# A change to a kernel

A Trainium2 kernel in raw Bass. Each change is traced through the code before it is run; then its result is given, and at the end why.

## The inputs

From the reference program:

~~~python
kernel_name = 'mk_gnn_preln_d4_gnn_r8_098d6d'
~~~

The reference program's inputs, by name, type and shape:

~~~text
x: float32 [6250, 64]
src: int32 [200000]
dst: int32 [200000]
edge_attr_32: float32 [200000, 32]
edge_attr_64: float32 [200000, 64]
edge_weight: float32 [200000]
L0_gnn_u: float32 [16, 1]
L0_gnn_W1: float32 [97, 128]
L0_gnn_b1: float32 [128]
L0_gnn_W2: float32 [128, 64]
L0_gnn_b2: float32 [64]
L1_gnn_W: float32 [128, 64]
L1_gnn_b: float32 [64]
L2_gnn_eps: float32 [1]
L3_gnn_w_msg: float32 [2, 128, 192]
L3_gnn_b_msg: float32 [2, 128]
L3_gnn_w_ih: float32 [2, 192, 128]
L3_gnn_w_hh: float32 [2, 192, 64]
L3_gnn_b_ih: float32 [2, 192]
L3_gnn_b_hh: float32 [2, 192]
~~~

## The kernel

This version passes the check below. Parts that the changes do not touch are left out, as marked.

~~~python
from contextlib import ExitStack
import concourse.bass as bass
from concourse import mybir
from concourse.alu_op_type import AluOpType as ALU
F32 = mybir.dt.float32
BF16 = mybir.dt.bfloat16
FP16 = mybir.dt.float16
I32 = mybir.dt.int32
ACT = mybir.ActivationFunctionType
AX_X = mybir.AxisListType.X
PE, DVE, ACTE = mybir.EngineType.PE, mybir.EngineType.DVE, mybir.EngineType.Activation
SPE = mybir.EngineType.SP
P = 128
N = 6250
E = 200000
EP = 125
NT = E // EP
D = 64
DA = 32
HID = 128
HI = -(-N // P)
W = 8
KEYW = HI * W
NWIN = 800
WGRP = 3
SLAB_W = 40
NSLAB = NWIN // SLAB_W
SLAB = SLAB_W * W
NPAD = NWIN * W
NB = NPAD // P
HGRP = 16
TPAD = NT + WGRP
RU = 16
RG = RU // 2
WT = NWIN * RU // NT
QUAD = 4
NG = NT // RG
ROW = DA + 3
TB = -(-NT // P)
# ... lines 40 to 45 stand in the diff
    made = 0
    def __init__(self, nc, turn=""):
        super().__init__()
        self.nc, self.turn = nc, turn
    def sb(self, name, shape, dt):
        return self.enter_context(self.nc.sbuf_tensor(name + self.turn, shape, dt))
    def ps(self, name, shape, dt=F32):
        return self.enter_context(self.nc.psum_tensor(name + self.turn, shape, dt))
    def sem(self, name):
        Scope.made += 1
        handle = self.nc.alloc_semaphore(f"{name}_{Scope.made}")
        self.spent.append(handle)
        return handle
    def block(self):
        return self.enter_context(self.nc.Block())
class Serial:
    def __init__(self, eng, sem):
        self.eng, self.sem, self.n = eng, sem, 0
    def __call__(self, ins):
        self.n += 1
        ins.then_inc(self.sem, 1)
        self.eng.wait_ge(self.sem, self.n)
def clear_spent(nc):
    nc.clear_and_free_semaphores(Scope.spent)
    Scope.spent.clear()
    nc.all_engine_barrier()
def two_parts(queue, out, in_, sem):
    queue.dma_start(out[0:112], in_[0:112]).then_inc(sem, 16)
    queue.dma_start(out[112:EP], in_[112:EP]).then_inc(sem, 16)
def prepare_keys(nc, g, src, dst, edge_weight):
    with Scope(nc) as s:
        raw_i = s.sb("raw_i", [EP, 2, NT], I32)
        raw_w = s.sb("raw_w", [EP, NT], F32)
        part_i = s.sb("part_i", [EP, NT], I32)
        tile_i = s.sb("tile_i", [P, 2, TB, EP], I32)
        tile_f = s.sb("tile_f", [P, 2, TB, EP], F32)
        key_i = s.sb("key_i", [EP, 4, NT], I32)
        count_i = s.sb("count_i", [P, NWIN], I32)
        turned = s.ps("turned", [P, 8, 512])
        loaded = s.sem("loaded")
        consts = s.sem("consts")
        dve_step = s.sem("dve_step")
        tiles_float = s.sem("tiles_float")
        turned_ready = s.sem("turned_ready")
        turned_used = s.sem("turned_used")
        block = s.block()
        @block.sync
        def _(sp):
            sp.dma_start(raw_i[:, 0, :], src.rearrange("(p j) -> p j", p=EP)).then_inc(loaded, 16)
            sp.dma_start(raw_i[:, 1, :], dst.rearrange("(p j) -> p j", p=EP)).then_inc(loaded, 16)
            sp.dma_start(raw_w[:, :], edge_weight.rearrange("(p j) -> p j", p=EP)).then_inc(loaded, 16)
        @block.scalar
        def _(act):
            for n, x in enumerate((src, dst)):
                rows = x.rearrange("(t e) -> t e", e=EP)
                full = (TB - 1) * P
                act.dma_start(tile_i[:, n, 0:TB - 1, :],
                              rows[0:full, :].rearrange("(b t) e -> t b e", t=P)).then_inc(loaded, 16)
                act.dma_start(tile_i[0:TLAST, n, TB - 1, :], rows[full:NT, :]).then_inc(loaded, 16)
        @block.gpsimd
        def _(pool):
            pool.iota(count_i[:, :], pattern=[[1, NWIN]], base=0, channel_multiplier=0).then_inc(consts, 1)
            pool.iota(g["rowid_i"][:, :], pattern=[[0, 1]], base=0, channel_multiplier=1).then_inc(consts, 1)
# ... lines 109 to 111 left out
            pool.wait_ge(consts, 5)
            pool.affine_select(out=g["ident"][:, :], in_=g["ident"][:, :], compare_op=ALU.not_equal, fill=1.0,
                               base=0, pattern=[[-1, P]], channel_multiplier=1).then_inc(consts, 1)
            pool.affine_select(out=g["below"][:, :], in_=g["below"][:, :], compare_op=ALU.is_gt, fill=0.0,
                               base=0, pattern=[[1, P]], channel_multiplier=-1).then_inc(consts, 1)
            pool.tensor_copy(g["iota"][:, :], count_i[:, 0:512]).then_inc(consts, 1)
            pool.tensor_copy(g["rowid"][:, :], g["rowid_i"][:, :]).then_inc(consts, 1)
            pool.memset(g["mkeys"][:, NT:TPAD], -1.0).then_inc(consts, 1)
            pool.memset(g["lo_tiles"][:, NT:TPAD], 0.0).then_inc(consts, 1)
        @block.tensor
        def _(pe):
            pe.wait_ge(tiles_float, 4)
            pe.wait_ge(consts, 11)
            for n in range(2):
                for b in range(TB):
                    rows = P if b < TB - 1 else TLAST
                    last = nc.tensor.transpose(turned[0:EP, 4 * n + b // 4, (b % 4) * P:(b % 4) * P + rows],
                                               tile_f[0:rows, n, b, :], g["ident"][0:rows, 0:rows])
                last.then_inc(turned_ready, 1)
        @block.vector
        def _(dve):
            step = Serial(dve, dve_step)
            dve.wait_ge(loaded, 7 * 16)
            for n in range(2):
                nc.vector.tensor_copy(tile_f[:, n, 0:TB - 1, :], tile_i[:, n, 0:TB - 1, :]).then_inc(tiles_float, 1)
                nc.vector.tensor_copy(tile_f[0:TLAST, n, TB - 1, :],
                                      tile_i[0:TLAST, n, TB - 1, :]).then_inc(tiles_float, 1)
            dve.wait_ge(consts, 11)
            nc.vector.memset(g["zerob"][:, :], 0.0).then_inc(dve_step, 1)
            nc.vector.tensor_copy(g["identb"][:, :], g["ident"][:, :]).then_inc(dve_step, 1)
            nc.vector.tensor_copy(g["belowb"][:, :], g["below"][:, :]).then_inc(dve_step, 1)
            nc.vector.tensor_scalar(g["winbase"][:, :], count_i[:, :], 512.0, None, ALU.mult).then_inc(dve_step, 1)
            nc.vector.tensor_copy(g["sdw"][:, :, 0], raw_i[:, 0, :]).then_inc(dve_step, 1)
            nc.vector.tensor_copy(g["sdw"][:, :, 1], raw_i[:, 1, :]).then_inc(dve_step, 1)
            nc.vector.tensor_copy(g["sdw"][:, :, 2], raw_w[:, :]).then_inc(dve_step, 1)
            step.n = 7
            step(nc.vector.tensor_single_scalar(part_i[:, :], raw_i[:, 0, :], P - 1, ALU.bitwise_and))
            step(nc.vector.tensor_copy(g["lo"][:, 0:NT], part_i[:, :]))
            step(nc.vector.tensor_single_scalar(part_i[:, :], raw_i[:, 0, :], 7, ALU.arith_shift_right))
            step(nc.vector.tensor_copy(g["hi"][:, 0:NT], part_i[:, :]))
            step(nc.vector.memset(g["lo"][:, NT:NT + RG], 0.0))
            step(nc.vector.memset(g["hi"][:, NT:NT + RG], 0.0))
            step(nc.vector.tensor_copy(g["iota_rg"][:, :, :], g["iota"][:, 0:P].unsqueeze(2).broadcast_to([P, P, RG])))
            dve.wait_ge(tiles_float, 4)
            for op, c in ((ALU.min, 0), (ALU.max, 1)):
                step(nc.vector.tensor_reduce(g["span"][:, c, 0:TB - 1], tile_f[:, 1, 0:TB - 1, :], AX_X, op))
                step(nc.vector.tensor_reduce(g["span"][0:TLAST, c, TB - 1:TB], tile_f[0:TLAST, 1, TB - 1:TB, :],
                                             AX_X, op))
            for n in range(2):
                dve.wait_ge(turned_ready, n + 1)
                flat = turned[0:EP, 4 * n:4 * n + 4, :].rearrange("p a b -> p (a b)")
                if n:
                    step(nc.vector.tensor_copy(g["dkey"][:, 0:NT], flat[:, 0:NT]))
                step(nc.vector.tensor_copy(key_i[:, n, :], flat[:, 0:NT]))
            s_i, d_i, u_i, v_i = (key_i[:, n, :] for n in range(4))
            step(nc.vector.tensor_single_scalar(u_i, d_i, 3, ALU.arith_shift_right))
            step(nc.vector.tensor_single_scalar(v_i, d_i, W - 1, ALU.bitwise_and))
            step(nc.vector.tensor_single_scalar(d_i, s_i, 7, ALU.arith_shift_right))
# ... lines 170 to 176 stand in the diff
    nc.vector.tensor_tensor(out_lo, g["iota_rg"][0:EP, :, :], keys(g["lo"], P), ALU.is_equal)
    return nc.vector.tensor_tensor(out_hi, g["iota_rg"][0:EP, 0:HI, :], keys(g["hi"], HI), ALU.is_equal)
def count_sources(nc, g):
    with Scope(nc) as s:
        oh_lo = s.sb("hist_lo", [EP, 2, P, RG], BF16)
        oh_hi = s.sb("hist_hi", [EP, 2, HI, RG], BF16)
        totals = s.sb("totals", [P, HI], F32)
        upto = s.sb("upto", [P, HI], F32)
        zeros = s.sb("zeros", [P, HI], F32)
        hist = s.ps("hist", [P, HI])
        sums = s.ps("sums", [P, 2, HI])
        oh_ready = s.sem("oh_ready")
        oh_used = s.sem("oh_used")
        sums_ready = s.sem("sums_ready")
        dve_step = s.sem("dve_step")
        block = s.block()
        @block.vector
        def _(dve):
            step = Serial(dve, dve_step)
            step(nc.vector.memset(zeros[:, :], 0.0))
            with dve.Fori(0, NG // 2) as i:
                for h in range(2):
                    dve.wait_ge(oh_used, 2 * i + h + 1)
                    one_hots(nc, g, oh_lo[:, h], oh_hi[:, h], 2 * i + h).then_inc(oh_ready, 1)
            dve.wait_ge(oh_used, NG + 2)
            step(nc.vector.tensor_copy(g["out_deg"][:, 0:HI], hist[:, :]))
            step(nc.vector.memset(g["out_deg"][:, HI:NB], 0.0))
            dve.wait_ge(sums_ready, 1)
            step(nc.vector.tensor_copy(totals[:, :], sums[:, 1, :]))
            step(nc.vector.tensor_tensor_scan(upto[:, :], totals[:, :], zeros[:, :], 0.0, ALU.add, ALU.add))
            step(nc.vector.tensor_tensor(upto[:, :], upto[:, :], totals[:, :], ALU.subtract))
            step(nc.vector.tensor_tensor(g["start"][:, 0:HI], sums[:, 0, :], upto[:, :], ALU.add))
        @block.tensor
        def _(pe):
            pe.sem_inc(oh_used, 2)
            nc.tensor.matmul(hist[:, :], g["zerob"][:, 0:P], g["zerob"][:, 0:HI], start=True, stop=True)
            with pe.Fori(0, NG // 2) as i:
                for h in range(2):
                    pe.wait_ge(oh_ready, 2 * i + h + 1)
                    for u in range(RG):
                        last = nc.tensor.matmul(hist[:, :], oh_lo[:, h, :, u], oh_hi[:, h, :, u], start=False,
                                                stop=True, skip_group_check=True)
                    last.then_inc(oh_used, 1)
            pe.wait_ge(dve_step, 2)
            nc.tensor.matmul(sums[:, 0, :], g["below"][:, :], g["out_deg"][:, 0:HI], start=True, stop=True)
            nc.tensor.matmul(sums[:, 1, :], g["ones"][:, :], g["out_deg"][:, 0:HI], start=True,
                             stop=True).then_inc(sums_ready, 1)
def rank_and_build(nc, g, edge_attr_32, sorted_rows, slabs):
    with Scope(nc) as s:
        oh_lo = s.sb("oh_lo", [EP, 2, P, RG], BF16)
        oh_hi = s.sb("oh_hi", [EP, 2, HI, RG], BF16)
        lo_rows_b = s.sb("lo_rows_b", [P, 2, 2, QUAD, EP], BF16)
        lo_rows_f = s.sb("lo_rows_f", [P, 2, 2, QUAD, EP], F32)
        earlier = s.sb("earlier", [EP, 2, 2, QUAD, EP], BF16)
        counts = s.sb("counts", [P, 2, HI], F32)
        picked = s.sb("picked", [EP, 2, RG, HI], BF16)
        place = s.sb("place", [EP, 2, RG], F32)
        place_i = s.sb("place_i", [EP, 2, RG], I32)
        attr = s.sb("attr", [EP, 2, RG, DA], F32)
# ... lines 236 to 242 stand in the diff
        same0 = s.ps("same0", [EP, QUAD * EP])
        same1 = s.ps("same1", [EP, QUAD * EP])
        count_rows = [s.ps(f"count_rows{b}", [EP, 2, HI]) for b in range(2)]
        running = s.ps("running", [P, HI])
        oh_ready = s.sem("oh_ready")
        turned_ready = s.sem("turned_ready")
        lo_rows_ready = s.sem("lo_rows_ready")
        same_ready = s.sem("same_ready")
        earlier_ready = s.sem("earlier_ready")
        counts_ready = s.sem("counts_ready")
        count_rows_ready = s.sem("count_rows_ready")
        updated = s.sem("updated")
        placed = s.sem("placed")
        places_ready = s.sem("places_ready")
        rows_ready = s.sem("rows_ready")
        attr0 = s.sem("attr0")
        attr1 = s.sem("attr1")
        scattered0 = s.sem("scattered0")
# ... lines 261 to 266 stand in the diff
        slab_free = s.sem("slab_free")
        stored = [s.sem(f"slab_stored{b}") for b in range(2)]
        block = s.block()
        same = (same0, same1)
        MOST = NWIN * NT
        RING = 2 * SLAB_W // WT
        attr_in, scattered = (attr0, attr1), (scattered0, scattered1)
        attrs = edge_attr_32.rearrange("(p j) c -> p (j c)", p=EP)
        ALL = 16 * RG
        @block.sync
        def _(sp):
            sp.sem_inc(slab_free, RING)
            with sp.Fori(0, NG // 2 // RING) as r:
                for k in range(2):
                    with sp.Fori(0, RING // 2) as m:
                        i = r * RING + k * (RING // 2) + m
                        for h in range(2):
                            sp.wait_ge(rows_ready, 2 * i + h + 1)
                            sp.dma_start(attr[:, h].rearrange("p j c -> p (j c)"),
                                         attrs[:, bass.ds((2 * i + h) * RG * DA, RG * DA)]).then_inc(attr_in[h], 16)
                    n = r * 2 + k
                    sp.wait_ge(copied, n * SLAB_W + SLAB_W + 2)
                    sp.dma_start(slabs[bass.ds(n, 1), :, :].rearrange("a p (h c) -> p (a h) c", c=SLAB),
                                 slab[:, :, k * SLAB:(k + 1) * SLAB]).then_inc(stored[k], 16)
                    sp.wait_ge(stored[k], r * 16 + 16)
                    sp.sem_inc(slab_free, RING // 2)
        @block.gpsimd
        def _(pool):
            with pool.Fori(0, NG // 2) as i:
                for h in range(2):
                    pool.wait_ge(places_ready, 2 * i + h + 1)
                    pool.wait_ge(rows_ready, 2 * i + h + 3)
                    pool.sem_inc(pool_turns, 1)
                    for u in range(RG):
                        pool.indirect_dma_start(sorted_rows[:, :],
                                                bass.IndirectOffsetOnAxis(ap=place_i[:, h, u:u + 1], axis=0),
                                                rows[:, h, u, :], None).then_inc(scattered[h], 16)
            for h in range(2):
                pool.wait_ge(scattered[h], ALL * NG // 2)
        @block.vector
        def _(dve):
            def lo_hi(n, h):
                one_hots(nc, g, oh_lo[:, h], oh_hi[:, h], n).then_inc(oh_ready, 1)
            def mask(n, h):
                for q in range(2):
                    dve.wait_ge(same_ready, 2 * n + q + 1)
                    nc.vector.tensor_tensor(earlier[:, h, q], same[q][:, :].rearrange("p (u e) -> p u e", u=QUAD),
                                            g["belowb"][0:EP, 0:EP].unsqueeze(1).broadcast_to([EP, QUAD, EP]),
                                            ALU.mult).then_inc(earlier_ready, 1)
            def pick(n, h, u):
                if u % 2 == 0:
                    dve.wait_ge(count_rows_ready, n * RG + u + 3)
                nc.vector.tensor_tensor_reduce(out=picked[:, h, u, :], in0=count_rows[u // 2 % 2][:, u % 2, :],
# ... lines 320 to 341 stand in the diff
            mask(0, 0)
            def turn(i, first):
                before, offset = load_ranges(nc, g["win_table"], DVE, i * WT, WT, MOST)
                for h in range(2):
                    n = 2 * i + h
                    dve.wait_ge(count_rows_ready, n * RG + 1)
                    dve.wait_ge(placed, n * RG + 4)
                    lo_hi(n + 1, 1 - h)
                    for u in range(RG):
                        if u % 2 == 0:
                            window(i, (h * RG + u) // 2, before, offset)
                        pick(n, h, u)
                        if u == 5:
                            mask(n + 1, 1 - h)
                    dve.wait_ge(placed, n * RG + RG + 4)
                    if not first:
                        dve.wait_ge(scattered[h], ALL * i)
                    nc.vector.tensor_copy(place_i[:, h, :], place[:, h, :]).then_inc(places_ready, 1)
            turn(0, True)
            with dve.Fori(1, NG // 2) as i:
                turn(i, False)
        @block.scalar
        def _(act):
            act.sem_inc(rows_ready, 2)
            def lo_rows(n, h, q):
                act.wait_ge(turned_ready, n + 1)
                nc.scalar.copy(lo_rows_b[:, h, q], turned[:, q, :, 0:EP])
                nc.scalar.copy(lo_rows_f[:, h, q], turned[:, q, :, 0:EP]).then_inc(lo_rows_ready, 1)
            def window(k, j, before):
                act.wait_ge(used, before[j + 1] + 2)
                nc.scalar.copy(slab[:, :, bass.ds(k * (WT * W) + j * W, W)], part[j % 2][:, :, :]
                               ).then_inc(copied, 1)
            nc.scalar.copy(counts[:, 0, :], g["start"][:, 0:HI]).then_inc(counts_ready, 1)
            for q in range(2):
                lo_rows(0, 0, q)
            def turn(i, k, first):
                before, _ = load_ranges(nc, g["win_table"], ACTE, i * WT, WT, MOST)
                act.wait_ge(slab_free, i + 1)
                for h in range(2):
                    n = 2 * i + h
                    for u in range(RG):
                        act.wait_ge(updated, n * RG + u + 1)
                        nc.scalar.copy(counts[:, (u + 1) % 2, :], running[:, :]).then_inc(counts_ready, 1)
                        if u in (1, 3):
                            lo_rows(n + 1, 1 - h, u // 2)
                        if u == 5:
                            act.wait_ge(attr_in[h], 16 * (i + 1))
                            if not first:
                                act.wait_ge(scattered[h], ALL * i)
                            nc.scalar.copy(rows[:, h, :, 0:DA], attr[:, h])
                            nc.scalar.copy(rows[:, h, :, DA:ROW],
                                           g["sdw"][:, bass.ds(n * RG, RG), :]).then_inc(rows_ready, 1)
                        if u % 2 and h * RG + u > 1:
                            window(k, (h * RG + u) // 2 - 1, before)
                window(k, WT - 1, before)
            turn(0, 0, True)
            with act.Fori(1, RING) as k:
                turn(k, k, False)
            with act.Fori(1, NG // 2 // RING) as r:
                with act.Fori(0, RING) as k:
                    turn(r * RING + k, k, False)
        @block.tensor
        def _(pe):
            pe.sem_inc(count_rows_ready, 1)
            def turn(n, h):
                pe.wait_ge(oh_ready, n + 1)
                for q in range(2):
                    for u in range(QUAD):
                        last = nc.tensor.transpose(turned[:, q, u, 0:EP],
                                                   oh_lo[:, h, :, q * QUAD + u], g["identb"][0:EP, 0:EP])
                last.then_inc(turned_ready, 1)
            def compare(n, h):
                for q in range(2):
                    pe.wait_ge(lo_rows_ready, 2 * n + q + 1)
                    for u in range(QUAD):
                        x = lo_rows_b[:, h, q, u, :]
                        last = nc.tensor.matmul(same[q][:, u * EP:(u + 1) * EP], x, x, start=True, stop=True)
                    last.then_inc(same_ready, 1)
            def chain(n, h, u):
                q, v = divmod(u, QUAD)
                if v == 0:
                    pe.wait_ge(earlier_ready, 2 * n + q + 1)
                pe.wait_ge(counts_ready, n * RG + u + 1)
                nc.tensor.matmul(running[:, :], oh_lo[:, h, :, u], oh_hi[:, h, :, u], start=False, stop=True,
                                 skip_group_check=True).then_inc(updated, 1)
                if u % 2 == 0:
                    pe.wait_ge(placed, n * RG + u + 2)
                out = count_rows[u // 2 % 2][:, u % 2, :]
                nc.tensor.matmul(out, lo_rows_f[:, h, q, v, :], counts[:, u % 2, :], start=True, stop=False)
                nc.tensor.matmul(out, earlier[:, h, q, v, :], oh_hi[:, h, :, u], start=False,
                                 stop=True).then_inc(count_rows_ready, 1)
            def window(i, j, before):
                out = part[j % 2][:, :, :].rearrange("p a b -> p (a b)")
                pe.wait_ge(copied, i * WT + j + 1)
                nc.tensor.matmul(out, g["zerob"][0:EP, 0:P], g["zerob"][0:EP, 0:KEYW], start=True, stop=True)
                with pe.Fori(before[j], before[j + 1]) as v:
                    slot = v & 1
# ... lines 439 to 445 stand in the diff
            pe.sem_inc(copied, 2)
            nc.tensor.matmul(running[:, :], g["ident"][:, :], g["start"][:, 0:HI], start=True, stop=True)
            turn(0, 0)
            compare(0, 0)
            with pe.Fori(0, NG // 2) as i:
                before, _ = load_ranges(nc, g["win_table"], PE, i * WT, WT, MOST)
                for h in range(2):
                    n = 2 * i + h
                    turn(n + 1, 1 - h)
                    for u in range(RG):
                        if u == 5:
                            compare(n + 1, 1 - h)
                        chain(n, h, u)
                        if u % 2:
                            window(i, (h * RG + u) // 2, before)
def scan_sorted(nc, g, sorted_rows, scanned, carries):
    J = 160
    STEPS = NT // J
    with Scope(nc) as s:
        rows = [s.sb(f"scan_rows{b}", [EP, J, ROW], F32) for b in range(2)]
        out = [s.sb(f"scan_out{b}", [EP, J, 2 * DA], F32) for b in range(2)]
        cap = s.sb("cap", [EP, J], F32)
        differs = s.sb("differs", [EP, J], F32)
        last_key = s.sb("last_key", [EP, 1], F32)
        carry = s.sb("carry", [EP, 2 * DA], F32)
        state = s.sb("state", [2 * DA, EP], F32)
        turned_carry = s.sb("turned_carry", [2 * DA, EP], F32)
        key_row = s.sb("key_row", [2 * DA, EP], F32)
        keep = s.sb("keep", [2 * DA, EP], F32)
        keep_cap = s.sb("keep_cap", [DA, EP], F32)
        carry_in = s.sb("carry_in", [EP, 2 * DA], F32)
        ps_carry = s.ps("ps_carry", [2 * DA, EP])
        ps_key = s.ps("ps_key", [2 * DA, EP])
        ps_in = s.ps("ps_in", [EP, 2 * DA])
        rows_in = [s.sem(f"rows_in{b}") for b in range(2)]
        rows_out = [s.sem(f"rows_out{b}") for b in range(2)]
        dve_step = s.sem("dve_step")
        scans_done = s.sem("scans_done")
        pe_done = s.sem("pe_done")
        shifted = s.sem("shifted")
        carried = s.sem("carried")
        block = s.block()
        src_v = sorted_rows[:, :].rearrange("(p j) c -> p j c", p=EP)
        dst_v = scanned[:, :].rearrange("(p j) c -> p j c", p=EP)
        @block.sync
        def _(sp):
            for k in range(STEPS):
                if k >= 2:
                    sp.wait_ge(scans_done, k - 1)
                two_parts(sp, rows[k % 2][:, :, :], src_v[:, k * J:(k + 1) * J, :], rows_in[k % 2])
        @block.scalar
        def _(act):
            for k in range(STEPS):
                act.wait_ge(scans_done, k + 1)
                two_parts(act, dst_v[:, k * J:(k + 1) * J, :], out[k % 2][:, :, :], rows_out[k % 2])
            act.wait_ge(carried, 1)
            act.dma_start(carries[:, :], carry_in[:, :]).then_inc(rows_out[0], 16)
            act.wait_ge(rows_out[0], 16 * (STEPS + 1))
            act.wait_ge(rows_out[1], 16 * STEPS)
        @block.vector
        def _(dve):
# ... lines 507 to 509 left out
            for k in range(STEPS):
# ... lines 511 to 514 left out
                nc.vector.tensor_tensor(same[:, 0:1], src_c[:, 0:1], last_key[:, :], ALU.is_equal)
                step(nc.vector.tensor_tensor(same[:, 1:J], src_c[:, 1:J], src_c[:, 0:J - 1], ALU.is_equal))
# ... lines 517 to 523 left out
                for f in range(DA):
                    nc.vector.tensor_tensor_scan(ok[:, :, f], cap[:, :], rk[:, :, f], carry[:, f:f + 1],
                                                 ALU.min, ALU.max)
                    last = nc.vector.tensor_tensor_scan(ok[:, :, DA + f], same, rk[:, :, f],
                                                        carry[:, DA + f:DA + f + 1], ALU.mult, ALU.add)
                last.then_inc(scans_done, 1)
# ... lines 530 to 535 left out
            step(nc.vector.tensor_tensor(keep[:, 1:EP], key_row[:, 1:EP], key_row[:, 0:EP - 1], ALU.is_equal))
# ... lines 537 to 547 left out
        def _(pe):
            pe.wait_ge(dve_step, 2 + 4 * STEPS)
            nc.tensor.matmul(ps_key[:, :], last_key[:, :].broadcast_to([EP, 2 * DA]), g["ident"][0:EP, 0:EP],
# ... lines 551 to 554 left out
def locate_runs(nc, g):
    with Scope(nc) as s:
# ... lines 557 to 564 left out
        def _(dve):
# ... lines 566 to 577 left out
            step(nc.vector.tensor_tensor(part[:, :], part[:, :], test[:, :], ALU.subtract))
# ... lines 579 to 582 left out
def gather_runs(nc, pool, g, scanned, carries, ends, carry_in, sem):
    for b in range(HI):
        pool.indirect_dma_start(ends[:, b, :], None, scanned[:, :],
                                bass.IndirectOffsetOnAxis(ap=g["end_i"][:, b:b + 1], axis=0)).then_inc(sem, 16)
        pool.indirect_dma_start(carry_in[:, b, :], None, carries[:, :],
                                bass.IndirectOffsetOnAxis(ap=g["end_part_i"][:, b:b + 1], axis=0)
                                ).then_inc(sem, 16)
def find_ranges(nc, g, scratch):
    Q = KB + 1
    ROWLEN = Q * P
    with Scope(nc) as s:
# ... lines 594 to 619 left out
        def _(pool):
            pool.iota(count_i[:, :], pattern=[[1, NT]], base=0, channel_multiplier=0).then_inc(consts, 1)
            pool.memset(zero[:, :], 0.0).then_inc(consts, 1)
        @block.tensor
        def _(pe):
            for c in range(2):
                for b in range(TB):
                    rows = P if b < TB - 1 else TLAST
                    last = nc.tensor.matmul(spread[:, 4 * c + b // 4, (b % 4) * P:(b % 4) * P + rows],
                                            g["span"][0:rows, c, b:b + 1].broadcast_to([rows, P]),
                                            g["ident"][0:rows, 0:rows], start=True, stop=True)
            last.then_inc(spread_ready, 1)
            pe.wait_ge(ends_ready, 1)
            for c in range(2):
                last = nc.tensor.transpose(spread[0:Q, 0, c * P:(c + 1) * P], ends[:, c, :], g["ident"][:, :])
            last.then_inc(turned_ready, 1)
        @block.vector
        def _(dve):
# ... lines 638 to 669 left out
            step(nc.vector.tensor_scalar(steps[:, win], steps[:, win], float(WGRP - 1), 683.0, ALU.add, ALU.mult))
# ... lines 671 to 678 left out
            for part, n, size, table in ((win, NWIN, WGRP, g["win_table"]), (blk, NB, HGRP, g["blk_table"])):
# ... lines 680 to 682 left out
                step(nc.vector.tensor_tensor(cum[:, part], cum[:, part], steps[:, part], ALU.subtract))
                step(nc.vector.scalar_tensor_tensor(table[:, 1:2 * n + 1:2], cum[:, part], float(size), left[:, part],
                                                    ALU.mult, ALU.subtract))
        @block.sync
        def _(sp):
# ... lines 688 to 690 left out
            sp.dma_start(row[:, :, :], scratch[:, :, :].rearrange("c q p -> c (q p)").unsqueeze(0)).then_inc(stored, 16)
def load_ranges(nc, table, engine, first, count, most):
    _, v = nc.values_load_multi_w_load_instructions(table[0:1, bass.ds(first * 2, 2 * count + 2)], engines=[engine],
                                                    min_val=0, max_val=most, skip_runtime_bounds_check_because=RANGES)
    return [x & ((1 << 20) - 1) for x in v[0::2]], v[1::2]
def split_three(step, nc, out, rest, x):
    step(nc.vector.memset(out[:, :, 3 * D:3 * D + 1], 1.0))
    step(nc.vector.tensor_copy(out[:, :, 0:D], x))
    step(nc.vector.tensor_tensor(rest, x, out[:, :, 0:D], ALU.subtract))
    step(nc.vector.tensor_copy(out[:, :, D:2 * D], rest))
    step(nc.vector.tensor_tensor(rest, rest, out[:, :, D:2 * D], ALU.subtract))
    step(nc.vector.tensor_copy(out[:, :, 2 * D:3 * D], rest))
def sum_over_sources(nc, turn, slabs, parts, first_two, third):
    PH = 7
    PIECES = HI // PH
    with Scope(nc, turn) as s:
# ... lines 707 to 715 left out
        def _(sp):
            with sp.Fori(0, NSLAB) as n:
                for k in range(PIECES):
                    sp.wait_ge(piece_used, n * PIECES + k + 1)
                    sp.dma_start(piece[k][:, :, :].rearrange("p a b -> p (a b)"),
                                 slabs[bass.ds(n, 1), :, k * PH * SLAB:(k + 1) * PH * SLAB]
                                 .rearrange("a p c -> p (a c)")).then_inc(piece_in[k], 16)
        @block.tensor
        def _(pe):
# ... lines 725 to 727 left out
            with pe.Fori(0, NSLAB // 2) as i:
                for b in range(2):
                    pe.wait_ge(copied2, i * 2 + b + 1)
                    pe.wait_ge(copied1, i * 2 + b + 1)
                    for k in range(PIECES):
                        pe.wait_ge(piece_in[k], (i * 2 + b) * 16 + 16)
                        for j in range(PH):
# ... lines 735 to 737 left out
                            last = nc.tensor.matmul(sum1[b][:, :], parts[:, hb, 2 * D:3 * D + 1], piece[k][:, j, :], **ends)
                        last.then_inc(piece_used, 1)
        @block.scalar
        def _(act):
            with act.Fori(0, NSLAB // 2) as i:
                for b in range(2):
                    act.wait_ge(piece_used, (i * 2 + b + 2) * PIECES)
                    nc.scalar.copy(first_two[:, bass.ds((i * 2 + b) * SLAB, SLAB)], sum2[b][:, :]).then_inc(copied2, 1)
        @block.vector
        def _(dve):
            with dve.Fori(0, NSLAB // 2) as i:
                for b in range(2):
                    dve.wait_ge(piece_used, (i * 2 + b + 2) * PIECES)
                    nc.vector.tensor_copy(third[:, bass.ds((i * 2 + b) * SLAB, SLAB)], sum1[b][:, :]
                                          ).then_inc(copied1, 1)
def wide(x, width=D):
    return x.unsqueeze(2).broadcast_to([P, x.shape[1], width])
def layer_norm_relu(step, nc, act_sqrt, g, out, tmp, col):
# ... lines 756 to 759 left out
    step(nc.vector.tensor_tensor(out[:, :, :], x, wide(mean), ALU.subtract))
# ... lines 761 to 766 left out
def edge_statistics_layer(nc, g, scanned, carries, x_in, u, w1, b1, w2, b2):
    NF = 3 * DA
    with Scope(nc) as s:
# ... lines 770 to 801 left out
        def _(sp):
            sp.dma_start(w1_sb[:, :], w1[0:NF, :]).then_inc(loaded, 16)
            sp.dma_start(w1_u[:, :], w1[NF:NF + 1, :].rearrange("a h -> h a")).then_inc(loaded, 16)
            sp.dma_start(u_col[:, :], u[0:1, 0:1].broadcast_to([HID, 1])).then_inc(loaded, 16)
            sp.dma_start(bias[:, :], b1.unsqueeze(1)).then_inc(loaded, 16)
            sp.dma_start(w2_sb[:, :], w2).then_inc(loaded, 16)
            sp.dma_start(b2_row[:, :], b2.unsqueeze(0).broadcast_to([P, D])).then_inc(loaded, 16)
# ... lines 809 to 815 left out
        def _(dve):
# ... lines 817 to 824 left out
            step(nc.vector.tensor_tensor(x[:, :, :], x[:, :, :], b2_row[:, :].unsqueeze(1).broadcast_to([P, HI, D]),
# ... lines 826 to 852 left out
        def _(pe):
            pe.wait_ge(feats_ready, 1)
            for c in range(CH):
# ... lines 856 to 858 left out
                for a in range(n):
                    last = nc.tensor.transpose(turned[c % 2][:, a, :], feats[:, 4 * c + a, :], g["ident"][:, :])
                last.then_inc(turned_ready, 1)
# ... lines 862 to 866 left out
            for c in range(OC):
# ... lines 868 to 871 left out
                for a in range(n):
                    b = 8 * c + a
                    last = nc.tensor.matmul(ps_out[c % 2][:, a, :], hidden[:, b * P:(b + 1) * P], w2_sb[:, :],
                                            start=True, stop=True)
                last.then_inc(out_ready, 1)
def kept(nc, ctx, g):
    for name, shape, dt in (
        ("ident", [P, P], F32), ("identb", [P, P], BF16), ("below", [P, P], F32), ("belowb", [P, P], BF16),
        ("ones", [P, P], F32), ("zerob", [P, 512], BF16), ("iota", [P, 512], FP16), ("rowid", [P, 1], F32),
# ... lines 881 to 888 left out
def kept_to_rank(nc, ctx, g):
    for name, shape, dt in (("winbase", [P, NWIN], F32), ("mkeys", [EP, TPAD], F32), ("lo_tiles", [EP, TPAD], BF16),
                            ("sdw", [EP, NT, 3], F32), ("lo", [EP, NT + RG], FP16), ("hi", [EP, NT + RG], FP16),
                            ("iota_rg", [P, P, RG], FP16)):
# ... lines 893 to 923 left out
def convolution_layer(nc, g, slabs, w, b):
    CH = -(-HI // 4)
    with Scope(nc) as keep:
# ... lines 927 to 933 left out
        with Scope(nc) as s:
# ... lines 935 to 957 left out
            def _(sp):
# ... lines 959 to 964 left out
                sp.dma_start(b_row[:, :], b.unsqueeze(0).broadcast_to([P, D])).then_inc(loaded, 16)
            @block.tensor
            def _(pe):
                def turn(c):
                    if c >= 2:
                        pe.wait_ge(turned_copied, c - 1)
                    for a in range(min(4, HI - 4 * c)):
                        last = nc.tensor.transpose(turned[c % 2][:, a * P:(a + 1) * P], h[:, 4 * c + a, :],
                                                   g["ident"][:, :])
                    last.then_inc(turned_ready, 1)
                turn(0)
                pe.wait_ge(loaded, 6 * 16)
                for c in range(CH):
# ... lines 978 to 982 left out
                    for a in range(min(4, HI - 4 * c)):
# ... lines 984 to 988 left out
                        last = nc.tensor.matmul(summed[c % 2][:, a, :], third[:, nodes], w_b1[:, :],
                                                start=False, stop=True)
                    last.then_inc(ready, 1)
# ... lines 992 to 1007 left out
            def _(dve):
# ... lines 1009 to 1014 left out
                step(nc.vector.tensor_tensor(x[:, :, :], x[:, :, :], b_row[:, :].unsqueeze(1).broadcast_to([P, HI, D]),
# ... lines 1016 to 1032 left out
def scan_messages(nc, g, table, scanned, carries, edge_attr_64):
    MOST = NB * NT
    HALF = HGRP // 2
    J = NT // NB
    STEPS = NT // J
    with Scope(nc) as s:
# ... lines 1039 to 1046 left out
        keys = s.sb("block_keys", [EP, HGRP], F32)
        hot = s.sb("block_hot", [EP, HGRP, P], F32)
        base = s.sb("block_base", [P, NB], F32)
# ... lines 1050 to 1066 left out
        keys_ready = s.sem("keys_ready")
        made = s.sem("made")
# ... lines 1069 to 1074 left out
        def _(pool):
            pool.sem_inc(scans_done, 2)
            pool.sem_inc(index_used, 2)
            with pool.Fori(0, STEPS // 2) as i:
                for b in range(2):
# ... lines 1080 to 1082 left out
                    for j in range(J):
                        pool.indirect_dma_start(got[b][:, j, :], None, table[:, :],
                                                bass.IndirectOffsetOnAxis(ap=index[b][:, j:j + 1], axis=0)
                                                ).then_inc(gathered[b], 16)
        @block.scalar
        def _(act):
            with act.Fori(0, STEPS // 2) as i:
                before, _ = load_ranges(nc, g["blk_table"], ACTE, i * 2, 2, MOST)
                for b in range(2):
                    act.wait_ge(index_used, 2 * i + b + 1)
                    nc.scalar.copy(index[b][:, :], g["dst_sorted"][:, bass.ds((2 * i + b) * J, J)]
                                   ).then_inc(index_ready, 1)
                    act.wait_ge(used, before[b + 1] * HGRP + HGRP)
                    nc.scalar.copy(g["attr_sum"][:, bass.ds((i * 2 + b) * (D + 1), D + 1)], total[b][:, :]
                                   ).then_inc(copied, 1)
        @block.vector
        def _(dve):
            for b in range(2):
                nc.vector.memset(attr[b][:, :, D:D + 1], 1.0).then_inc(consts, 1)
            nc.vector.tensor_copy(iota_f[:, :], g["iota"][:, 0:P]).then_inc(consts, 1)
            nc.vector.tensor_scalar(base[:, :], g["iota"][:, 0:NB], float(P), None, ALU.mult).then_inc(consts, 1)
            nc.vector.memset(carry[:, :], 0.0).then_inc(carry_ready, 1)
            dve.wait_ge(consts, 4)
            dve.sem_inc(made, HGRP)
            with dve.Fori(0, STEPS // 2) as i:
                before, offset = load_ranges(nc, g["blk_table"], DVE, i * 2, 2, MOST)
                for b in range(2):
                    with dve.Fori(before[b], before[b + 1]) as v:
                        t = nc.s_assert_within(v * HGRP - offset[b], 0, NT - HGRP,
                                               skip_runtime_bounds_check_because=RANGES)
                        dve.wait_ge(made, v * HGRP + HGRP)
                        nc.vector.tensor_scalar(keys[:, :], g["dkey"][:, bass.ds(t, HGRP)],
                                                base[0:EP, bass.ds(i * 2 + b, 1)], None,
                                                ALU.subtract).then_inc(keys_ready, 1)
                        dve.wait_ge(keys_ready, v + 1)
                        for j in range(HGRP):
                            dve.wait_ge(used, v * HGRP + j + 1)
                            nc.vector.tensor_scalar(hot[:, j, :], iota_f[0:EP, :], keys[:, j:j + 1], None,
                                                    ALU.is_equal).then_inc(made, 1)
# ... lines 1122 to 1124 left out
                    w = g["w_sorted"][:, bass.ds(n * J, J)]
                    nc.vector.tensor_tensor(got[b][:, :, :], got[b][:, :, :], w.unsqueeze(2).broadcast_to([EP, J, D]),
# ... lines 1127 to 1130 left out
                    for f in range(D):
                        last = nc.vector.tensor_tensor_scan(out[b][:, :, f], g["same_src"][:, bass.ds(n * J, J)],
                                                            got[b][:, :, f], carry[:, f:f + 1], ALU.mult, ALU.add)
                    last.then_inc(scans_done, 1)
# ... lines 1135 to 1145 left out
        def _(pe):
            pe.sem_inc(used, HGRP)
            pe.sem_inc(copied, 2)
            with pe.Fori(0, STEPS // 2) as i:
                before, _ = load_ranges(nc, g["blk_table"], PE, i * 2, 2, MOST)
                for b in range(2):
# ... lines 1152 to 1154 left out
                    with pe.Fori(before[b], before[b + 1]) as v:
                        for j in range(HGRP):
                            if j % HALF == 0:
                                pe.wait_ge(attr_in[j // HALF], v * 16 + 16)
                            pe.wait_ge(made, v * HGRP + HGRP + j + 1)
# ... lines 1160 to 1166 left out
        def _(sp):
# ... lines 1168 to 1170 left out
            with sp.Fori(0, STEPS // 2) as i:
                before, offset = load_ranges(nc, g["blk_table"], SPE, i * 2, 2, MOST)
                for b in range(2):
                    n = 2 * i + b
                    with sp.Fori(before[b], before[b + 1]) as v:
                        t = nc.s_assert_within(v * HGRP - offset[b], 0, NT - HGRP,
                                               skip_runtime_bounds_check_because=RANGES)
                        for k in range(2):
                            sp.wait_ge(used, v * HGRP + (k + 1) * HALF)
                            sp.dma_start(attr[k][:, :, 0:D], attr_rows[:, bass.ds(t + k * HALF, HALF), :]
                                         ).then_inc(attr_in[k], 16)
                    sp.wait_ge(scans_done, n + 3)
                    two_parts(sp, dst_v[:, bass.ds(n * J * D, J * D)], out[b][:, :, :].rearrange("p j f -> p (j f)"),
# ... lines 1184 to 1189 left out
def weighted_layer(nc, g, table, scanned, carries, eps, edge_attr_64):
    with Scope(nc) as keep:
# ... lines 1192 to 1201 left out
        with Scope(nc) as s:
# ... lines 1203 to 1211 left out
            def _(sp):
                sp.dma_start(factor[:, :], eps.unsqueeze(0).broadcast_to([P, 1])).then_inc(loaded, 16)
# ... lines 1214 to 1236 left out
def turn_weights(nc, g, t, w_msg, b_msg, w_ih, w_hh, b_ih, b_hh, wd, ws2, we, w_in, w_hid):
    with Scope(nc, f"_round{t}") as s:
# ... lines 1239 to 1251 left out
        def _(sp):
            sp.dma_start(msg[:, 0:2 * D], w_msg[t, :, 0:2 * D]).then_inc(loaded, 16)
            sp.dma_start(msg[:, 2 * D:4 * D], w_msg[t, :, D:3 * D]).then_inc(loaded, 16)
            sp.dma_start(msg[:, 4 * D:4 * D + 1], b_msg[t, :].unsqueeze(1)).then_inc(loaded, 16)
# ... lines 1256 to 1258 left out
            sp.dma_start(hid[:, 0, D:D + 1], b_hh[t, 0:G].unsqueeze(1)).then_inc(loaded, 16)
            sp.dma_start(bias[:, :], b_ih[t, 0:G].unsqueeze(1)).then_inc(loaded, 16)
            sp.dma_start(hid[0:D, 2, 0:D], w_hh[t, G:3 * D, :]).then_inc(loaded, 16)
            sp.dma_start(hid[0:D, 2, D:D + 1], b_hh[t, G:3 * D].unsqueeze(1)).then_inc(loaded, 16)
            sp.wait_ge(cleared, 1)
            sp.dma_start(hid[0:D, 1, D:D + 1], b_ih[t, G:3 * D].unsqueeze(1)).then_inc(loaded, 16)
# ... lines 1265 to 1290 left out
def gated_update(nc, g, t, h, first_two, third, wd, ws2, we, w_in, w_hid):
    CH = -(-HI // 4)
    PAIRS = -(-HI // 2)
    with Scope(nc, f"_round{t}") as s:
# ... lines 1295 to 1328 left out
        def _(pe):
            def turn(c):
# ... lines 1331 to 1334 left out
                for a in range(blocks(c)):
# ... lines 1336 to 1339 left out
                    last = nc.tensor.transpose(ps_c[:, a, :], scaled[:, c % 2, a, :], g["ident"][:, :])
                last.then_inc(turned_ready, 1)
            turn(0)
            pe.wait_ge(ones_ready, 1)
            for c in range(CH):
# ... lines 1345 to 1358 left out
                for p in pairs(c):
                    if p >= 4:
                        pe.wait_ge(pre_ready, p - 3)
                    for k in range(paired(p)):
# ... lines 1363 to 1365 left out
                        last = nc.tensor.matmul(gates[p % 4][:, k, 0:3 * D], at[:, c % 2, col:col + P], w_in[:, :],
                                                start=False, stop=True, skip_group_check=True)
                    last.then_inc(gates_ready, 1)
        @block.scalar
        def _(act):
            def copy(c):
# ... lines 1372 to 1375 left out
                for out, bank, rows in ((ht, ps_h, D), (et, ps_e, D + 1)):
                    last = nc.scalar.copy(out[0:rows, c % 2, 0:n * P].rearrange("p (a b) -> p a b", b=P), bank[:, 0:n, :])
                last.then_inc(copied_act, 1)
# ... lines 1379 to 1398 left out
        def _(dve):
            step = Serial(dve, dve_step)
            for b in range(2):
                last = nc.vector.memset(ht[D:D + 1, b, :], 1.0)
            last.then_inc(ones_ready, 1)
# ... lines 1404 to 1423 left out
            def update(p):
# ... lines 1425 to 1427 left out
                step(nc.vector.tensor_tensor(d, state, new[:, p % 2, 0:n, :], ALU.subtract))
# ... lines 1429 to 1529 left out
~~~

## The check

Each version is built for the chip and then run in the instruction-level simulator with its race detector on. The run must end, and the outputs must be finite and agree with the reference within bounds. A version can fail by a data race, a semaphore race, a deadlock, NaN or inf, wrong values, a read of memory that it has not written, or a refusal by the build. The simulator fills memory that was never written with NaN and refuses most reads of bytes that still belong to an earlier tile.

## Change 1, to the kernel above

~~~diff
--- before.py
+++ after.py
@@ -40,6 +40,7 @@
 TLAST = NT - (TB - 1) * P
 KB = -(-NWIN // P)
 HUGE = 3.0e38
+KEY_SCALE = 1.0 / 8
 RANGES = "the ranges are worked out within the tiles"
 class Scope(ExitStack):
     spent = []
@@ -170,7 +171,7 @@
             step(nc.vector.scalar_tensor_tensor(raw_w[:, :], d_i, float(W), v_i, ALU.mult, ALU.add))
             step(nc.vector.scalar_tensor_tensor(g["mkeys"][:, 0:NT], u_i, 512.0, raw_w[:, :], ALU.mult, ALU.add))
             step(nc.vector.tensor_single_scalar(v_i, s_i, P - 1, ALU.bitwise_and))
-            step(nc.vector.tensor_copy(g["lo_tiles"][:, 0:NT], v_i))
+            step(nc.vector.tensor_scalar(g["lo_tiles"][:, 0:NT], v_i, KEY_SCALE, None, ALU.mult))
 def one_hots(nc, g, out_lo, out_hi, n):
     def keys(x, width):
         return x[:, bass.ds(n * RG, RG)].unsqueeze(1).broadcast_to([EP, width, RG])
@@ -236,7 +237,8 @@
         rows = s.sb("rows", [EP, 2, RG, ROW], F32)
         low = s.sb("low", [EP, 2 * P * WGRP], BF16)
         high = s.sb("high", [EP, 2 * WGRP * KEYW], BF16)
-        iota_g = s.sb("iota_g", [P, P, WGRP], BF16)
+        window_keys = s.sb("window_keys", [EP, 2 * WGRP], FP16)
+        iota_g = s.sb("iota_g", [P, KEYW, WGRP], FP16)
         slab = s.sb("slab", [P, HI, 2 * SLAB], BF16)
         turned = s.ps("turned_lo", [P, 2, QUAD, P], BF16)
         part = [s.ps(f"part{b}", [P, HI, W]) for b in range(2)]
@@ -261,6 +263,7 @@
         scattered1 = s.sem("scattered1")
         pool_turns = s.sem("pool_turns")
         iota_ready = s.sem("iota_ready")
+        keys_ready = s.sem("keys_ready")
         made = s.sem("made")
         used = s.sem("used")
         copied = s.sem("copied")
@@ -320,22 +323,25 @@
                                                in1=oh_hi[:, h, :, u], scale=1.0, scalar=0.0, op0=ALU.mult,
                                                op1=ALU.add, accum_out=place[:, h, u:u + 1]).then_inc(placed, 1)
             def window(i, j, before, offset):
+                base = g["winbase"][0:EP, bass.ds(i * WT + j, 1)]
                 with dve.Fori(before[j], before[j + 1]) as v:
                     t = nc.s_assert_within(v * WGRP - offset[j], 0, NT, skip_runtime_bounds_check_because=RANGES)
                     slot = v & 1
-                    base = g["winbase"][0:EP, bass.ds(i * WT + j, 1)]
+                    keys = window_keys[:, bass.ds(slot * WGRP, WGRP)]
                     dve.wait_ge(used, v + 1)
+                    nc.vector.tensor_scalar(keys, g["mkeys"][:, bass.ds(t, WGRP)], base, KEY_SCALE,
+                                            ALU.subtract, ALU.mult).then_inc(keys_ready, 1)
                     nc.vector.tensor_tensor(
                         low[:, bass.ds(slot * (P * WGRP), P * WGRP)].rearrange("p (a b) -> p a b", b=WGRP),
-                        iota_g[0:EP, :, :],
+                        iota_g[0:EP, 0:P, :],
                         g["lo_tiles"][:, bass.ds(t, WGRP)].unsqueeze(1).broadcast_to([EP, P, WGRP]), ALU.is_equal)
-                    for k in range(WGRP):
-                        last = nc.vector.tensor_scalar(high[:, bass.ds(slot * (WGRP * KEYW) + k * KEYW, KEYW)],
-                                                       g["iota"][0:EP, 0:KEYW], base,
-                                                       g["mkeys"][:, bass.ds(t + k, 1)], ALU.add, ALU.is_equal)
-                    last.then_inc(made, 1)
-            nc.vector.tensor_copy(iota_g[:, :, :], g["iota"][:, 0:P].unsqueeze(2).broadcast_to([P, P, WGRP])
-                                  ).then_inc(iota_ready, 1)
+                    dve.wait_ge(keys_ready, v + 1)
+                    nc.vector.tensor_tensor(
+                        high[:, bass.ds(slot * (WGRP * KEYW), WGRP * KEYW)].rearrange("p (a b) -> p a b", b=WGRP),
+                        iota_g[0:EP, :, :], keys.unsqueeze(1).broadcast_to([EP, KEYW, WGRP]), ALU.is_equal
+                    ).then_inc(made, 1)
+            nc.vector.tensor_scalar(iota_g[:, :, :], g["iota"][:, 0:KEYW].unsqueeze(2).broadcast_to([P, KEYW, WGRP]),
+                                    KEY_SCALE, None, ALU.mult).then_inc(iota_ready, 1)
             dve.wait_ge(iota_ready, 1)
             dve.sem_inc(placed, 4)
             lo_hi(0, 0)
@@ -439,7 +445,7 @@
                     pe.wait_ge(made, v + 1)
                     for k in range(WGRP):
                         last = nc.tensor.matmul(out, low[:, bass.DynSlice(slot * (P * WGRP) + k, P, WGRP)],
-                                                high[:, bass.ds(slot * (WGRP * KEYW) + k * KEYW, KEYW)],
+                                                high[:, bass.DynSlice(slot * (WGRP * KEYW) + k, KEYW, WGRP)],
                                                 start=False, stop=True, skip_group_check=True)
                     last.then_inc(used, 1)
             pe.sem_inc(used, 2)
~~~

### Trace

**Step 1. Hunks in order.**
- New constant `KEY_SCALE = 1.0 / 8`.
- `prepare_keys`: `lo_tiles[:, 0:NT]` becomes `v_i * 0.125` instead of a copy.
- `rank_and_build` tiles: new `window_keys` [125, 6] FP16. `iota_g` goes from [128,128,3] BF16 to [128,392,3] FP16.
- New semaphore `keys_ready`.
- DVE `window`: `base` is hoisted out of the loop. A `tensor_scalar` writes `keys` and increments `keys_ready`. `low` compares against `iota_g[0:EP, 0:P, :]`. The three `tensor_scalar` into `high` become one `tensor_tensor` after a wait, laid out (a b) with b = 3. `iota_g` is filled with scaled values.
- PE `window`: `high` is read with step WGRP.

**Step 2. Constants.** HI = ceil(6250/128) = 49, W = 8, KEYW = 392, NT = 1600, TPAD = 1603, NWIN = 800, WT = 800·16/1600 = 8. `iota_g` is 392·3·2 = 2352 bytes per partition against 768. With `window_keys` at 12 bytes the growth is about 1.6 KiB before padding. The printed rank tiles come to about 98 KiB (slab 62720 bytes is the largest), and the `kept_to_rank` tiles shown to about 40 KiB. Part of the kept list is left out, so the total cannot be formed; the growth is small and nothing printed points to the limit.

**Step 3. Is `lo_tiles` still exact, and does each reader know the scale?** `v_i` is 0..127; times 0.125 it has at most 7 significant bits, and BF16 holds 8. The input is int32 and the immediate 0.125: the Trainium skill's scalar-operand page says an instruction immediate is fp32 whatever the dtype of the other scalar, and the Vector engine computes in fp32, so 0.125 is not truncated to 0. The only printed reader is `window`, which compares with `iota_g[0:EP, 0:P, :]`, now p·0.125 in FP16. Both sides are exact, so equality holds precisely when p equals the low part. The pad columns NT..TPAD stay 0.0, which selects row 0; the `high` side must then be all zero (step 5). The histogram uses `g["lo"]`, a different tile, still unscaled.

**Step 4. `iota_g`.** Source `g["iota"]` is [128,512] FP16 holding 0..511 exactly. Columns 0..391, broadcast to [128,392,3], times 0.125 reach 48.875, nine significant bits, exact in FP16's eleven. The fill increments `iota_ready`, and `dve.wait_ge(iota_ready, 1)` follows before any `window`. Shapes agree on both sides, and all 128 partitions are written; readers take 0:125.

**Step 5. Can FP16 keys overflow or round into a false match?** `mkeys` = u·512 + hi·8 + (d & 7), with u at most 781 and the rest at most 391. `keys` = (mkeys − 512·window)·0.125.
- In the window: 0..391 becomes 0..48.875, exact.
- A later window: at least 512/8 = 64, above 48.875, and rounding cannot bring it below 64. The top is about 400263/8 = 50033, under FP16's 65504.
- An earlier window: at most (−512 + 391)/8 = −15.125, negative; rounding keeps the sign.
- Pad key −1: in window 0 it is −0.125, no match; in window 799 it is −409089/8 ≈ −51136, finite.

Unscaled, −409089 would have overflowed FP16; the factor prevents that. The fp32 subtraction is exact below 2^24. The order `in − scalar` is what `scan_messages` uses with `dkey` and `base`. So the one-hots match the old `iota + base == mkeys`.

**Step 6. Operands of the new instructions.** `keys` output: FP16 [125,3] at element offset slot·3, i.e. 0 or 6 bytes, a multiple of 2. `base` is an fp32 [125,1] pointer, the second scalar an immediate; only two pointers would have to share a dtype. The `low` compare takes FP16 and BF16 inputs, each converted to fp32 on read; `mask` likewise mixes F32 and BF16. The `high` compare has two SBUF inputs, both starting at partition 0, so the different-quadrant hang does not apply. No accumulation is involved. `t` runs to NT at most, so `ds(t, 3)` ends at 1603 = TPAD.

**Step 7. `base` hoisted: a stale value?** It depends on `i*WT + j`, neither of which changes within the inner loop. `i` is 0 in `turn(0, True)` and the enclosing loop variable afterwards. `before` is likewise loaded outside and used in the loop bounds. Nothing goes stale.

**Step 8. Is `keys` visible to `high`?** A same-engine read-after-write needs a semaphore: the skill warns that the Vector drain does not make it safe. Here the write carries `.then_inc(keys_ready, 1)`, and `dve.wait_ge(keys_ready, v + 1)` stands before the read. Trip v = 0: 0→1, wait 1. Trip v = 1: 1→2, wait 2. At trip 700: 701. `v` runs on across windows, as `made` at `v + 1` also requires, and each v increments exactly once. The only incrementer is that DVE instruction, and the previous wait precedes the next increment, so no other increment can satisfy a wait. The intervening `low` compare needs nothing from `keys`, so the wait always ends.

**Step 9. Reuse of `keys`, `low`, `high`.** `pe.sem_inc(used, 2)` starts `used` at 2; PE trip v raises it to v+3. DVE trip v+2 waits `used` ≥ v+3 before the `keys` write. PE trip v waited `made` ≥ v+1, which fires on completion of the `high` compare that read `keys` slot v&1. So that read precedes the overwrite through DVE→PE→DVE. The same wait guards both one-hot slots.

**Step 10. Does `made` still cover `low`?** It now sits on the `high` compare, issued after `low` on the same engine. VectorE is strict FIFO, and its next operation does not start until the pipeline empties unless starts overlap; even then a later stream through the same pipe ends behind the earlier one. `low` has 384 elements per partition and is followed by 1176 of `high`, so its writes land first.

**Step 11. PE stride.** `DynSlice(slot*1176 + k, 392, 3)`: slot 1, k = 2 ends at 1176 + 2 + 391·3 = 2351, the last of 2352 elements. Column c of matmul k reads the element at c·3 + k, exactly where (a b) with b = 3 put key k. `low` is read by the same interleaving, so pairs match. N = 392 fits one bank, and the zeroing matmul before the loop is untouched.

**Step 12. Weighing.** No suspicion survived. The riskiest new access is the `high` compare reading `window_keys`, closed by `dve.wait_ge(keys_ready, v + 1)` for the read and `dve.wait_ge(used, v + 1)` for reuse. The riskiest number is the FP16 range, closed by 51136 < 65504. What remains is space in tiles not printed and builder rules not visible. The version is expected to pass.

Verdict before the run: it passes the check (chance of passing: 91 in 100).

### Result

The version passed the check.

## Why change 1 passed

A near version produced NaN or inf:

~~~text
NonfiniteError: window_keys has 49000 nonfinite elements, 33.33333333333333%
~~~

From that version to this one:

~~~diff
--- before.py
+++ after.py
@@ -41,4 +41,5 @@
 KB = -(-NWIN // P)
 HUGE = 3.0e38
+KEY_SCALE = 1.0 / 8
 RANGES = "the ranges are worked out within the tiles"
 class Scope(ExitStack):
@@ -171,5 +172,5 @@
             step(nc.vector.scalar_tensor_tensor(g["mkeys"][:, 0:NT], u_i, 512.0, raw_w[:, :], ALU.mult, ALU.add))
             step(nc.vector.tensor_single_scalar(v_i, s_i, P - 1, ALU.bitwise_and))
-            step(nc.vector.tensor_copy(g["lo_tiles"][:, 0:NT], v_i))
+            step(nc.vector.tensor_scalar(g["lo_tiles"][:, 0:NT], v_i, KEY_SCALE, None, ALU.mult))
 def one_hots(nc, g, out_lo, out_hi, n):
     def keys(x, width):
@@ -329,6 +330,6 @@
                     keys = window_keys[:, bass.ds(slot * WGRP, WGRP)]
                     dve.wait_ge(used, v + 1)
-                    nc.vector.tensor_scalar(keys, g["mkeys"][:, bass.ds(t, WGRP)], base, None, ALU.subtract
-                                            ).then_inc(keys_ready, 1)
+                    nc.vector.tensor_scalar(keys, g["mkeys"][:, bass.ds(t, WGRP)], base, KEY_SCALE,
+                                            ALU.subtract, ALU.mult).then_inc(keys_ready, 1)
                     nc.vector.tensor_tensor(
                         low[:, bass.ds(slot * (P * WGRP), P * WGRP)].rearrange("p (a b) -> p a b", b=WGRP),
@@ -340,6 +341,6 @@
                         iota_g[0:EP, :, :], keys.unsqueeze(1).broadcast_to([EP, KEYW, WGRP]), ALU.is_equal
                     ).then_inc(made, 1)
-            nc.vector.tensor_copy(iota_g[:, :, :], g["iota"][:, 0:KEYW].unsqueeze(2).broadcast_to([P, KEYW, WGRP])
-                                  ).then_inc(iota_ready, 1)
+            nc.vector.tensor_scalar(iota_g[:, :, :], g["iota"][:, 0:KEYW].unsqueeze(2).broadcast_to([P, KEYW, WGRP]),
+                                    KEY_SCALE, None, ALU.mult).then_inc(iota_ready, 1)
             dve.wait_ge(iota_ready, 1)
             dve.sem_inc(placed, 4)
~~~

The place most easily broken is the FP16 range of `window_keys`. The declaration gives FP16, whose largest finite value is 65504. `mkeys` minus `base` is at most 781·512 + 391 = 400263. With the pad key −1 in window 799 it is −1 − 799·512 = −409089. The line that keeps it right is `base, KEY_SCALE, ALU.subtract, ALU.mult`. The Vector engine computes in fp32, as the Trainium skill's VectorE page states, so the factor 1/8 is applied before the FP16 write. The extremes become about 50033 and −51136, both finite.

The near version wrote the bare difference. Its message counts 49000 nonfinite elements, a third of 147000 = 125·392·3: the broadcast read in the `high` compare, which fits one key column of three nonfinite on all 125 partitions. That column is likely a −1 pad, or a tile far from its window; the message does not say which.

The scale must reach every side of both compares. `iota_g` is filled with p/8, exact up to 48.875, and `lo_tiles` with values up to 15.875, exact in BF16. Keys of the window stay exact, a later window gives at least 64, and an earlier one at most −15.125, so no false match appears. These range facts come from the code and the formats.

The trace in hindsight. The forecast was right, and by the right cause: step 5 decided it, computing −409089/8 ≈ −51136 and noting that the unscaled value overflows FP16, which is what the near run reports. Its bounds 400263, 64 and −15.125 recount correctly, as do step 11's last index 2351 and the semaphore values of steps 8 and 9.

One figure is off. Step 2's "about 98 KiB" for the printed rank tiles is 99364 bytes, 97.0 KiB. Nothing rested on it.

Step 10's claim that the `low` writes land before `made` is inference about the Vector pipe. The result agrees with it in the simulator only; on a chip it is not run. The space total, open in step 2 because kept tiles are left out, is settled for the build.

To carry over. When a key difference is stored in a 16-bit float, compute its extremes over every window and pad value, not just the matching ones, and check that any scale is applied before the write and on both sides of the compare.
